# A change to a kernel

A Trainium2 kernel in Tile for eight cores. Each change is traced through the code before it is run; then its result is given, and at the end why.

## The inputs

From the reference program:

~~~python
kernel_name = 'mk_flamingo_gated_d1_seqx_r4_c52141'
~~~

The reference program's inputs, by name, type and shape, before any split over the cores:

~~~text
x: bfloat16 [8, 256, 512]
ctx_512: bfloat16 [8, 256, 128]
g_xattn: bfloat16 [1]
g_ffn: bfloat16 [1]
L0_ffn_gate_w: bfloat16 [1408, 512]
L0_ffn_up_w: bfloat16 [1408, 512]
L0_ffn_down_w: bfloat16 [512, 1408]
L0_ffn_gate_s: bfloat16 [1408]
L0_ffn_up_s: bfloat16 [1408]
L0_ffn_down_s: bfloat16 [512]
~~~

## The kernel

This version passes the check below.

~~~python
import concourse.bass as bass
from concourse import mybir
from concourse.libnrt import (
    PhysicalAddress,
    get_dma_mask_from_physical,
    logical_to_physical_core_id,
)
F32 = mybir.dt.float32
BF16 = mybir.dt.bfloat16
ALU = mybir.AluOpType
AF = mybir.ActivationFunctionType
ENG = mybir.EngineType
BRANCH = (ENG.PE, ENG.Activation, ENG.DVE, ENG.Pool, ENG.SP)
N_CORES = 8
GROUPS = [list(range(N_CORES))]
EPS = 1e-5
NT = 11
K_NORM2 = 170.0
def input_shard_spec():
    cores = ("core_a", "core_b", "hbm")
    return {
        "x": (cores, None, None),
        "ctx_512": (cores, None, None),
    }
def kernel(tc, ins, outs):
    nc = tc.nc
    x, ctx = ins["x"], ins["ctx_512"]
    gw, uw, dw = ins["L0_ffn_gate_w"], ins["L0_ffn_up_w"], ins["L0_ffn_down_w"]
    gs, us, ds = ins["L0_ffn_gate_s"], ins["L0_ffn_up_s"], ins["L0_ffn_down_s"]
    out = outs[0]
    with (
        tc.tile_pool(name="one", bufs=1) as one,
        tc.tile_pool(name="work", bufs=2) as work,
        tc.tile_pool(name="small", bufs=4) as small,
        tc.tile_pool(name="pp", bufs=3) as pp,
        tc.tile_pool(name="psc", bufs=2, space=bass.MemoryType.PSUM) as psc,
        tc.tile_pool(name="pgu", bufs=2, space=bass.MemoryType.PSUM) as pgu,
        tc.tile_pool(name="pm", bufs=2, space=bass.MemoryType.PSUM) as pm,
    ):
        x_sb = one.tile([128, 2, 512], BF16, name="x_sb")
        ctx_sb = one.tile([128, 2, 8, 16], BF16, name="ctx_sb")
        s_rows = one.tile([2 * NT, 128], BF16, name="s_rows")
        s_col = one.tile([128, 2 * NT], F32, name="s_col")
        h_col = one.tile([128, NT], F32, name="h_col")
        c_col = one.tile([128, NT], F32, name="c_col")
        ds_row = one.tile([128, 512], BF16, name="ds_row")
        ds_tg = one.tile([128, 512], BF16, name="ds_tg")
        g_t = one.tile([128, 4, NT * 128], BF16, name="g_t")
        u_t = one.tile([128, 4, NT * 128], BF16, name="u_t")
        d_t = one.tile([128, NT, 512], BF16, name="d_t")
        d_s = one.tile([128, NT, 512], BF16, name="d_s")
        g_in = one.tile([128, 2], BF16, name="g_in")
        tg_x = one.tile([128, 1], F32, name="tg_x")
        sq = one.tile([128, 16, 16], F32, name="sq")
        norm2 = one.tile([128, 16], F32, name="norm2")
        too_long = one.tile([128, 16], BF16, name="too_long")
        flag = one.tile([1, 1], mybir.dt.int32, name="flag")
        tg = one.tile([128, 2], F32, name="tg")
        ones = one.tile([128, 128], BF16, name="ones")
        ident = one.tile([128, 128], BF16, name="ident")
        neg_half = one.tile([128, 1], F32, name="neg_half")
        v_aug = one.tile([128, 2, 8, 17], BF16, name="v_aug")
        knat = one.tile([128, 2, 4 * 144], BF16, name="knat")
        km = one.tile([128, 4, 2, 128], BF16, name="km")
        recv = [
            one.tile([128, 8, n], BF16, name=f"recv{i}") for i, n in enumerate((512, 256, 256))
        ]
        class LayerNorm:
            def __init__(self, name, chunks):
                self.name, self.chunks = name, chunks
                self.st = small.tile([128, chunks, 6], F32, name=f"st_{name}", tag="st")
            def stats(self, i, src):
                nc.vector.bn_stats(self.st[:, i], src)
            def aggregate(self):
                self.mv = small.tile([128, 2], F32, name=f"mv_{self.name}", tag="mv")
                self.ve = small.tile([128, 1], F32, name=f"ve_{self.name}", tag="ve")
                nc.vector.bn_aggr(self.mv[:], self.st[:])
                nc.vector.tensor_scalar(self.ve[:], self.mv[:, 1:2], EPS, None, ALU.add)
            def rstd(self):
                self.rs = small.tile([128, 1], F32, name=f"rs_{self.name}", tag="rs")
                nc.gpsimd.tensor_tensor(self.rs[:], self.ve[:], neg_half[:], ALU.pow)
            def apply(self, dst, src):
                nc.vector.tensor_scalar(
                    dst, src, self.mv[:, 0:1], self.rs[:, 0:1], ALU.subtract, ALU.mult
                )
        kps, qt = {}, {}
        def bank(shape, dtype, name):
            whole = pm.tile([128, 512 if dtype == F32 else 1024], dtype, name=name, tag="m")
            n = 1
            for d in shape[1:]:
                n *= d
            flat = whole[0 : shape[0], 0:n]
            if len(shape) == 2:
                return flat
            dims = "abc"[: len(shape) - 1]
            sizes = {d: e for d, e in zip(dims[1:], shape[2:])}
            return flat.rearrange(f"p ({' '.join(dims)}) -> p {' '.join(dims)}", **sizes)
        def keys_transposed(half):
            kps[half] = bank([128, 2, 2, 128], BF16, f"kps{half}")
            for j in range(2):
                for t in range(2):
                    lo = 128 * (2 * half + j)
                    nc.tensor.transpose(kps[half][:, j, t], knat[:, t, lo : lo + 128], ident[:])
        sc_of, p_of, pv_of, x1_of, ln_of = {}, {}, {}, {}, {}
        def unit(i):
            return i // 8, (i % 8) // 2, i % 2
        def scores(i):
            s, j, t = unit(i)
            sc_of[i] = psc.tile([128, 2, 4, 128], F32, name=f"sc{i}", tag="sc")
            for h in range(2):
                rows = slice(64 * h, 64 * (h + 1))
                nc.tensor.matmul(
                    sc_of[i][:, h], lhsT=km[rows, j, t], rhs=qt[s][rows], start=True, stop=True
                )
        def exponent(i):
            p_of[i] = pp.tile([128, 2, 4, 128], BF16, name=f"p{i}", tag="p")
            nc.scalar.activation(p_of[i][:], sc_of[i][:], AF.Exp, scale=0.25)
        def values(i):
            s, j, t = unit(i)
            if t == 0:
                pv_of[s, j] = bank([128, 8, 17], F32, f"pv{s}{j}")
            for h in range(2):
                for g in range(4):
                    nc.tensor.matmul(
                        pv_of[s, j][:, 4 * h + g], lhsT=p_of[i][:, h, g],
                        rhs=v_aug[:, t, j + 4 * h], start=t == 0 and h == 0 and g == 0,
                        stop=t == 1, skip_group_check=True,
                    )
        def pair(t, j):
            return t.rearrange("p (h j e) -> p h j e", h=2, j=4)[:, :, j]
        def finalize(s, j):
            pv = pv_of[s, j]
            if j == 0:
                x1_of[s] = one.tile([128, 512], F32, name=f"x1_{s}")
                ln_of[s] = LayerNorm(f"f{s}", 8)
            rec = small.tile([128, 8, 1], F32, name=f"rec{s}{j}", tag="rec")
            nc.vector.reciprocal(rec[:], pv[:, :, 16:17])
            at = work.tile([128, 8, 16], F32, name=f"at{s}{j}", tag="at")
            nc.vector.tensor_tensor(
                at[:], pv[:, :, 0:16], rec[:].to_broadcast([128, 8, 16]), ALU.mult
            )
            nc.vector.scalar_tensor_tensor(
                pair(x1_of[s][:], j), at[:].rearrange("p (h g) d -> p h (g d)", h=2), tg_x[:],
                pair(x_sb[:, s], j), ALU.mult, ALU.add,
            )
            pair_stats(s, j)
        def pair_stats(s, j):
            for h in range(2):
                ln_of[s].stats(2 * j + h, pair(x1_of[s][:], j)[:, h])
        def subtract_max():
            q_half = one.tile([128, 2, 2, 4, 128], BF16, name="q_half")
            nc.vector.memset(q_half[:], 0.0)
            for s in range(2):
                for h in range(2):
                    rows = slice(64 * h, 64 * (h + 1))
                    nc.vector.tensor_copy(q_half[rows, s, h], qt[s][rows])
            pv = bank([128, 2, 17], F32, "pvx")
            with tc.For_i(0, 4, name="pairs") as j:
                for s, h, g0 in [(s, h, g0) for s in range(2) for h in range(2) for g0 in (0, 2)]:
                    sn = pgu.tile([128, 2, 256], F32, name=f"sn{s}{h}{g0}", tag="gu")
                    for n in range(2):
                        nc.tensor.matmul(
                            sn[:, n], lhsT=q_half[:, s, h, g0 + n],
                            rhs=km[:, bass.ds(j, 1)].rearrange("p c t k -> p (c t k)"),
                            start=True, stop=True,
                        )
                    top = small.tile([128, 2], F32, name=f"top{s}{h}{g0}", tag="top")
                    nc.vector.tensor_reduce(
                        out=top[:], in_=sn[:], axis=mybir.AxisListType.X, op=ALU.max
                    )
                    bias = small.tile([128, 2], F32, name=f"bias{s}{h}{g0}", tag="bias")
                    nc.vector.tensor_scalar(bias[:], top[:], -0.25, None, ALU.mult)
                    pn = work.tile([128, 2, 256], BF16, name=f"pn{s}{h}{g0}", tag="pn")
                    for n in range(2):
                        nc.scalar.activation(
                            pn[:, n], sn[:, n], AF.Exp, bias=bias[:, n : n + 1], scale=0.25
                        )
                    pt_ps = pgu.tile([128, 2, 2, 128], BF16, name=f"pt_ps{s}{h}{g0}", tag="gu")
                    for n in range(2):
                        for t in range(2):
                            nc.tensor.transpose(
                                pt_ps[:, n, t], pn[:, n, 128 * t : 128 * (t + 1)], ident[:]
                            )
                    pt = work.tile([128, 2, 2, 128], BF16, name=f"pt{s}{h}{g0}", tag="pt")
                    nc.vector.tensor_copy(pt[:], pt_ps[:])
                    for n in range(2):
                        for t in range(2):
                            nc.tensor.matmul(
                                pv[:, n], lhsT=pt[:, n, t],
                                rhs=v_aug[:, t, bass.ds(j + 4 * h, 1)].rearrange("p c e -> p (c e)"),
                                start=t == 0, stop=t == 1,
                            )
                    rec = small.tile([128, 2, 1], F32, name=f"recx{s}{h}{g0}", tag="recx")
                    nc.vector.reciprocal(rec[:], pv[:, :, 16:17])
                    at = work.tile([128, 2, 16], F32, name=f"atx{s}{h}{g0}", tag="atx")
                    nc.vector.tensor_tensor(
                        at[:], pv[:, :, 0:16], rec[:].to_broadcast([128, 2, 16]), ALU.mult
                    )
                    cols = x_sb[:, s, bass.ds(64 * j + (256 * h + 16 * g0), 32)]
                    nc.vector.scalar_tensor_tensor(
                        cols, at[:].rearrange("p h d -> p (h d)"), tg[:, 0:1], cols,
                        ALU.mult, ALU.add,
                    )
            for i in (11, 12):
                nc.scalar.activation(
                    sc_of[i][:].rearrange("p h g q -> p (h g q)"),
                    x_sb[:].rearrange("p s e -> p (s e)"), AF.Copy, scale=0.0,
                )
            nc.vector.memset(qt[1][:], 0.0)
            nc.vector.memset(tg_x[:], 0.0)
            nc.vector.memset(pv_of[1, 1], 1.0)
            for s, pairs in ((0, range(4)), (1, range(1))):
                for j in pairs:
                    nc.vector.tensor_copy(pair(x1_of[s][:], j), pair(x_sb[:, s], j))
                    pair_stats(s, j)
        zq = {}
        def queries_apply(s):
            zq[s] = work.tile([128, 4, 8, 16], BF16, name=f"zq{s}", tag="zq")
            src = x_sb[:, s].rearrange("p (c g d) -> p c g d", c=8, g=4)
            dst = zq[s][:].rearrange("p g c d -> p c g d")
            for g in (slice(0, 2), slice(2, 4)) if s == 0 else (slice(0, 4),):
                lns[s].apply(dst[:, :, g], src[:, :, g])
        def queries_transpose(s):
            qt[s] = one.tile([128, 4, 128], BF16, name=f"qt{s}")
            n = 2 if s == 0 else 4
            for g0 in range(0, 4, n):
                ps = pgu.tile([128, n, 128], BF16, name=f"qps{s}{g0}", tag="gu")
                for g in range(n):
                    nc.tensor.transpose(
                        ps[:, g], zq[s][:, g0 + g].rearrange("p c d -> p (c d)"), ident[:]
                    )
                nc.vector.tensor_copy(qt[s][:, g0 : g0 + n], ps[:])
        with tc.manual_schedule():
            nc.sync.dma_start(out=x_sb[:, 0], in_=x[0, 0:128, :])
            nc.scalar.dma_start(
                out=ctx_sb[:], in_=ctx[0].rearrange("(t p) (k d) -> p t k d", p=128, d=16)
            )
            nc.vector.memset(ones[:], 1.0)
            nc.vector.memset(neg_half[:], -0.5)
            nc.sync.dma_start(out=x_sb[:, 1], in_=x[0, 128:256, :])
            warm = small.tile([128, 1], F32, name="warm", tag="warm")
            nc.scalar.activation(warm[:], neg_half[:], AF.Exp)
            for i in range(3):
                lo, hi = 512 * i, min(512 * (i + 1), NT * 128)
                k0, k1 = 4 * i, min(4 * (i + 1), NT)
                nc.sync.dma_start_transpose(
                    out=d_t[:, k0:k1], in_=dw[:, 128 * k0 : 128 * k1]
                )
                for src, dst in ((gw, g_t), (uw, u_t)):
                    nc.sync.dma_start_transpose(out=dst[:, :, lo:hi], in_=src[lo:hi, :])
            nc.gpsimd.affine_select(
                out=ident[:], in_=ones[:], pattern=[[-1, 128]], compare_op=ALU.is_equal,
                fill=0.0, base=0, channel_multiplier=1,
            )
            for i, name in enumerate(("g_xattn", "g_ffn")):
                nc.gpsimd.dma_start(
                    out=g_in[:, i : i + 1],
                    in_=ins[name][:].unsqueeze(0).to_broadcast([128, 1]),
                )
            nc.gpsimd.dma_start(out=ds_row[:], in_=ds[:].unsqueeze(0).to_broadcast([128, 512]))
            for w, src in enumerate((gs, us)):
                nc.gpsimd.dma_start(
                    out=s_rows[NT * w : NT * (w + 1), :],
                    in_=src.rearrange("(k p) -> k p", p=128),
                )
            nc.vector.memset(knat[:], 0.0)
            nc.vector.memset(v_aug[:, :, :, 16:17], 1.0)
            heat = psc.tile([128, 4, 128], F32, name="heat", tag="sc")
            for i in range(6):
                nc.tensor.matmul(
                    heat[:], lhsT=ones[:], rhs=ones[:].unsqueeze(1).to_broadcast([128, 4, 128]),
                    start=True, stop=True,
                )
            lns = [LayerNorm(f"q{s}", 1) for s in range(2)]
            lns[0].stats(0, x_sb[:, 0])
            for h in range(2):
                nc.vector.tensor_copy(
                    knat[:].rearrange("p t (j e) -> p t j e", e=144)[:, :, :, 64 * h : 64 * h + 16],
                    ctx_sb[:, :, 4 * h : 4 * h + 4],
                )
            lns[0].aggregate()
            lns[0].rstd()
            nc.gpsimd.tensor_copy(v_aug[:, :, :, 0:16], ctx_sb[:])
            for half in range(2):
                keys_transposed(half)
                nc.scalar.copy(km[:, 2 * half : 2 * half + 2], kps[half])
            queries_apply(0)
            queries_transpose(0)
            scores(0)
            exponent(0)
            scores(1)
            nc.scalar.activation(tg[:], g_in[:], AF.Tanh)
            nc.gpsimd.tensor_copy(tg_x[:], tg[:, 0:1])
            nc.gpsimd.tensor_tensor(
                sq[:], ctx_sb[:].rearrange("p t k d -> p (t k) d"),
                ctx_sb[:].rearrange("p t k d -> p (t k) d"), ALU.mult,
            )
            lns[1].stats(0, x_sb[:, 1])
            lns[1].aggregate()
            lns[1].rstd()
            queries_apply(1)
            nc.gpsimd.tensor_scalar(ds_tg[:], ds_row[:], tg[:, 1:2], None, ALU.mult)
            def scale_down(k0, k1):
                for k in range(k0, k1):
                    nc.gpsimd.tensor_tensor(d_s[:, k], d_t[:, k], ds_tg[:], ALU.mult)
            scale_down(0, 5)
            for i in range(8):
                if i:
                    exponent(i)
                scores(i + 2)
                values(i)
                if i % 2:
                    finalize(*unit(i)[:2])
                if i == 2:
                    queries_transpose(1)
                if i == 3:
                    s_ps = pgu.tile([128, 2 * NT], BF16, name="s_ps", tag="gu")
                    nc.tensor.transpose(s_ps[:], s_rows[:], ident[0 : 2 * NT, 0 : 2 * NT])
                    nc.vector.tensor_copy(s_col[:], s_ps[:])
                    nc.vector.tensor_scalar(h_col[:], s_col[:, 0:NT], 0.5, None, ALU.mult)
                    nc.vector.tensor_tensor(c_col[:], h_col[:], s_col[:, NT:], ALU.mult)
                if i == 4:
                    nc.vector.tensor_reduce(
                        out=norm2[:], in_=sq[:], axis=mybir.AxisListType.X, op=ALU.add
                    )
                    nc.vector.tensor_scalar(too_long[:], norm2[:], K_NORM2, None, ALU.is_gt)
                if i == 6:
                    fl_ps = pgu.tile([1, 16], F32, name="fl_ps", tag="gu")
                    nc.tensor.matmul(
                        fl_ps[:], lhsT=ones[:, 0:1], rhs=too_long[:], start=True, stop=True
                    )
                    nc.vector.tensor_reduce(
                        out=flag[:], in_=fl_ps[:], axis=mybir.AxisListType.X, op=ALU.max
                    )
            def gate_up(w, k, b):
                return (g_t, u_t)[w][:, b, 128 * k : 128 * (k + 1)]
            groups = [(s, k, min(k + 2, NT)) for s in range(2) for k in range(0, NT, 2)]
            gu_of, zt_of, zf_of = {}, {}, {}
            hdn = [one.tile([128, NT, 128], BF16, name=f"hdn{s}") for s in range(2)]
            pieces = []
            halves = [slice(256 * n, 256 * (n + 1)) for n in range(2)]
            def normalize(s):
                zf_of[s] = work.tile([128, 512], BF16, name=f"zf{s}", tag="z")
                for cols in halves:
                    ln_of[s].apply(zf_of[s][:, cols], x1_of[s][:, cols])
            def transpose_z(s):
                if s not in zt_of:
                    zt_of[s] = one.tile([128, 4, 128], BF16, name=f"zt{s}")
                for n in range(2):
                    if s == 0:
                        ps = pgu.tile([128, 2, 128], BF16, name=f"zps{s}{n}", tag="gu")
                    else:
                        ps = bank([128, 2, 128], BF16, f"zps{s}{n}")
                    for b in range(2):
                        lo = 128 * (2 * n + b)
                        nc.tensor.transpose(ps[:, b], zf_of[s][:, lo : lo + 128], ident[:])
                    nc.vector.tensor_copy(zt_of[s][:, 2 * n : 2 * n + 2], ps[:])
            def multiply(n, only=None, redo=False):
                s, k0, k1 = groups[n]
                pool, tag = ((pgu, "gu"), (psc, "sc"))[n in (5, 6, 9, 10)]
                if only in (None, 0) and not redo:
                    gu_of[n] = pool.tile([128, 2, 2, 128], F32, name=f"gu{n}", tag=tag)
                for k in range(k0, k1) if only is None else (k0 + only,):
                    for w in range(2):
                        for b in range(4):
                            nc.tensor.matmul(
                                gu_of[n][:, w, k - k0], lhsT=gate_up(w, k, b),
                                rhs=zt_of[s][:, b], start=b == 0, stop=b == 3,
                            )
            def gate(n):
                s, k0, k1 = groups[n]
                th = small.tile([128, 2, 128], F32, name=f"th{n}", tag="th")
                for k in range(k0, k1):
                    nc.scalar.activation(
                        th[:, k - k0], gu_of[n][:, 0, k - k0], AF.Tanh, scale=h_col[:, k : k + 1]
                    )
                w = k1 - k0
                nc.vector.scalar_tensor_tensor(
                    th[:, 0:w], th[:, 0:w], 1.0, gu_of[n][:, 0, 0:w], ALU.add, ALU.mult
                )
                for k in range(k0, k1):
                    nc.vector.scalar_tensor_tensor(
                        hdn[s][:, k], th[:, k - k0], c_col[:, k : k + 1],
                        gu_of[n][:, 1, k - k0], ALU.mult, ALU.mult,
                    )
            def project(s, lo, hi):
                yo = bank([128, hi - lo], F32, f"yo{s}{lo}")
                for k in range(NT):
                    nc.tensor.matmul(
                        yo, lhsT=hdn[s][:, k], rhs=d_s[:, k, lo:hi],
                        start=k == 0, stop=k == NT - 1,
                    )
                o = one.tile([128, hi - lo], BF16, name=f"o{s}{lo}")
                nc.vector.tensor_tensor(o[:], yo, x1_of[s][:, lo:hi], ALU.add)
                pieces.append((s, lo, hi, o))
            ln_of[0].aggregate()
            ln_of[0].rstd()
            scale_down(5, 10)
            normalize(0)
            for i in range(8, 16):
                exponent(i)
                if i >= 13:
                    gate(i - 13)
                if i >= 11:
                    multiply(i - 11)
                if i + 2 < 16:
                    scores(i + 2)
                if i == 9:
                    unsafe = nc.values_load(flag[:], engines=BRANCH, min_val=0, max_val=128)
                values(i)
                if i == 10:
                    transpose_z(0)
                    with tc.If(unsafe > 0, name="long_keys"):
                        subtract_max()
                        ln_of[0].aggregate()
                        ln_of[0].rstd()
                        normalize(0)
                        transpose_z(0)
                if i % 2:
                    finalize(*unit(i)[:2])
            ln_of[1].aggregate()
            ln_of[1].rstd()
            scale_down(10, NT)
            gate(3)
            multiply(5)
            normalize(1)
            gate(4)
            transpose_z(1)
            gate(5)
            multiply(6)
            project(0, 0, 512)
            for n in range(6, 12):
                if n + 1 < 12:
                    multiply(n + 1)
                gate(n)
            project(1, 0, 256)
            project(1, 256, 512)
            with tc.collective(
                replica_groups=GROUPS, shared_outs=[r[:] for r in recv], sems=6
            ) as cc:
                for arm in tc.SwitchCoreId([ENG.Pool, ENG.SP, ENG.Activation], n=256):
                    r = arm.logical % N_CORES
                    base = arm.logical - r
                    par = arm.node_id_4
                    me = arm.pa.phys
                    def phys(q):
                        return logical_to_physical_core_id(base + q, par, trn_type="TRN2")
                    ph0 = phys(0)
                    pa0 = PhysicalAddress.from_phys(ph0, node_id=par)
                    groups = ((1, 4), (4, 8))
                    if r == 0:
                        cc.wait_entry_barrier(synchronizes=[t[:] for t in recv])
                    for i, (s, lo, hi, o) in enumerate(pieces):
                        if r:
                            cc.remote_dma(
                                recv[i][:, r], o[:], remote_sem=cc.sems[2 * i + (r >= 4)],
                                pid=pa0.pnc, routing_id=pa0.rid,
                                dma_engine_mask=get_dma_mask_from_physical(me, ph0),
                            )
                            continue
                        dst = out[:, 128 * s : 128 * (s + 1), lo:hi].rearrange("r p e -> p r e")
                        nc.sync.dma_start(out=dst[:, 0], in_=o[:])
                        for j, (r0, r1) in enumerate(groups):
                            total = sum(
                                get_dma_mask_from_physical(phys(q), ph0).bit_count()
                                for q in range(r0, r1)
                            )
                            cc.wait_inc(cc.sems[2 * i + j], total, acquire=[recv[i][:, r0:r1]])
                            queue = nc.scalar if i and j else nc.sync
                            queue.dma_start(out=dst[:, r0:r1], in_=recv[i][:, r0:r1])
~~~

## The check

Each version is built for the chip and then run in the instruction-level simulator with its race detector on. The run must end, and the outputs must be finite and agree with the reference within bounds. A version can fail by a data race, a semaphore race, a deadlock, NaN or inf, wrong values, a read of memory that it has not written, or a refusal by the build. The simulator fills memory that was never written with NaN and refuses most reads of bytes that still belong to an earlier tile. Tile gives a tile its slot at its first write; tiles of one tag take their slots in the order in which the code first writes them, while other ready work may be reordered; a deadlock over slots is found when the kernel is built.

## Change 1, to the kernel above

~~~diff
--- before.py
+++ after.py
@@ -208,11 +208,11 @@
                 )
             nc.vector.memset(qt[1][:], 0.0)
             nc.vector.memset(tg_x[:], 0.0)
+            nc.vector.memset(pv_of[1, 0], 1.0)
             nc.vector.memset(pv_of[1, 1], 1.0)
-            for s, pairs in ((0, range(4)), (1, range(1))):
-                for j in pairs:
-                    nc.vector.tensor_copy(pair(x1_of[s][:], j), pair(x_sb[:, s], j))
-                    pair_stats(s, j)
+            for j in range(4):
+                nc.vector.tensor_copy(pair(x1_of[0][:], j), pair(x_sb[:, 0], j))
+                pair_stats(0, j)
         zq = {}
         def queries_apply(s):
             zq[s] = work.tile([128, 4, 8, 16], BF16, name=f"zq{s}", tag="zq")
@@ -304,6 +304,10 @@
                 for k in range(k0, k1):
                     nc.gpsimd.tensor_tensor(d_s[:, k], d_t[:, k], ds_tg[:], ALU.mult)
             scale_down(0, 5)
+            nc.vector.tensor_reduce(
+                out=norm2[:], in_=sq[:], axis=mybir.AxisListType.X, op=ALU.add
+            )
+            nc.vector.tensor_scalar(too_long[:], norm2[:], K_NORM2, None, ALU.is_gt)
             for i in range(8):
                 if i:
                     exponent(i)
@@ -319,12 +323,7 @@
                     nc.vector.tensor_copy(s_col[:], s_ps[:])
                     nc.vector.tensor_scalar(h_col[:], s_col[:, 0:NT], 0.5, None, ALU.mult)
                     nc.vector.tensor_tensor(c_col[:], h_col[:], s_col[:, NT:], ALU.mult)
-                if i == 4:
-                    nc.vector.tensor_reduce(
-                        out=norm2[:], in_=sq[:], axis=mybir.AxisListType.X, op=ALU.add
-                    )
-                    nc.vector.tensor_scalar(too_long[:], norm2[:], K_NORM2, None, ALU.is_gt)
-                if i == 6:
+                if i == 3:
                     fl_ps = pgu.tile([1, 16], F32, name="fl_ps", tag="gu")
                     nc.tensor.matmul(
                         fl_ps[:], lhsT=ones[:, 0:1], rhs=too_long[:], start=True, stop=True
@@ -357,7 +356,7 @@
                     nc.vector.tensor_copy(zt_of[s][:, 2 * n : 2 * n + 2], ps[:])
             def multiply(n, only=None, redo=False):
                 s, k0, k1 = groups[n]
-                pool, tag = ((pgu, "gu"), (psc, "sc"))[n in (5, 6, 9, 10)]
+                pool, tag = ((pgu, "gu"), (psc, "sc"))[n in (3, 4, 7, 8, 11)]
                 if only in (None, 0) and not redo:
                     gu_of[n] = pool.tile([128, 2, 2, 128], F32, name=f"gu{n}", tag=tag)
                 for k in range(k0, k1) if only is None else (k0 + only,):
@@ -369,6 +368,19 @@
                             )
             def gate(n):
                 s, k0, k1 = groups[n]
+                if s:
+                    si = small.tile([128, 2, 128], F32, name=f"si{n}", tag="th")
+                    for k in range(k0, k1):
+                        nc.scalar.activation(
+                            si[:, k - k0], gu_of[n][:, 0, k - k0], AF.Silu,
+                            scale=s_col[:, k : k + 1],
+                        )
+                    for k in range(k0, k1):
+                        nc.vector.scalar_tensor_tensor(
+                            hdn[s][:, k], si[:, k - k0], s_col[:, NT + k : NT + k + 1],
+                            gu_of[n][:, 1, k - k0], ALU.mult, ALU.mult,
+                        )
+                    return
                 th = small.tile([128, 2, 128], F32, name=f"th{n}", tag="th")
                 for k in range(k0, k1):
                     nc.scalar.activation(
@@ -399,10 +411,8 @@
             normalize(0)
             for i in range(8, 16):
                 exponent(i)
-                if i >= 13:
-                    gate(i - 13)
-                if i >= 11:
-                    multiply(i - 11)
+                if i in (13, 15):
+                    gate((i - 13) // 2)
                 if i + 2 < 16:
                     scores(i + 2)
                 if i == 9:
@@ -416,16 +426,23 @@
                         ln_of[0].rstd()
                         normalize(0)
                         transpose_z(0)
-                if i % 2:
-                    finalize(*unit(i)[:2])
+                    finalize(1, 0)
+                if i >= 11:
+                    multiply((i - 11) // 2, (i - 11) % 2)
+                    if i % 2:
+                        finalize(*unit(i)[:2])
+            multiply(2, 1)
             ln_of[1].aggregate()
             ln_of[1].rstd()
             scale_down(10, NT)
+            multiply(3)
+            gate(2)
+            multiply(4)
+            normalize(1)
             gate(3)
             multiply(5)
-            normalize(1)
+            transpose_z(1)
             gate(4)
-            transpose_z(1)
             gate(5)
             multiply(6)
             project(0, 0, 512)
~~~

### Trace

1. The diff, hunk by hunk.
 - `subtract_max`: adds `nc.vector.memset(pv_of[1, 0], 1.0)`. The loop over `((0, range(4)), (1, range(1)))` becomes one over `x1_of[0]` only.
 - After `scale_down(0, 5)`: `norm2` and `too_long` are computed earlier.
 - `fl_ps` (pgu, tag "gu") moves from i == 6 to i == 3.
 - `multiply`: the psc set changes from (5, 6, 9, 10) to (3, 4, 7, 8, 11).
 - `gate`: for s = 1, a Silu path with tile `si` under tag "th".
 - Loop 8..15: gates at 13 and 15. Multiplies run in halves from i = 11.
 - `finalize(1, 0)` moves from the end of i = 9 to i = 10, after the `tc.If`. Other finalizes stay at odd i from 11.
 - Tail: a new order of `multiply`, `gate`, `normalize(1)`, `transpose_z(1)`.

2. `memset(pv_of[1, 0], 1.0)`. The view is fp32 [128, 8, 17] in PSUM, and VectorE may write 4-byte dtypes there. `unit(8)` = (1, 0, 0), so `values(8)` binds `pv_of[1, 0]`, and `values(9)` (t = 1) closes its sums. The key exists when `subtract_max` is traced at i = 10. Column 16 becomes 1.0, so the later reciprocal is finite. The operand is legal.

3. `x1_of[1]` is created in `finalize(1, 0)` when j == 0. That call now follows the If, and the branch no longer names `x1_of[1]` or `ln_of[1]`. `x1_of[0]` was finished at i = 7. Its eight stats slots are rewritten by `pair_stats(0, j)` for j = 0..3. On the long-key path `finalize(1, 0)` yields at × `tg_x` (0.0) + the updated `x_sb`, which is the wanted x1. No missing value here.

4. Early norm. `sq` is written by `nc.gpsimd.tensor_tensor(sq[:], ...)` in code before the reduce, and Tile adds the wait. `too_long` is ready before the i = 3 matmul. The "gu" order is qps10 (i = 2), s_ps, fl_ps (i = 3). s_ps is read by its copy into `s_col` before any further tile asks for a slot, and fl_ps is read by the reduce into `flag`. `values_load` stays at i = 9. These close.

5. Where does the moved `finalize(1, 0)` leave the pm slots? `pm` has bufs=2 and one tag "m"; every `bank(...)` takes one. First writes in code order: kps0, kps1, pv00, pv01, pv02, pv03, pv10 (i = 8), pv11 (i = 10), then pvx in the branch.
 - i = 8: `exponent(8)`, `scores(10)`, `values(8)`. pv10 takes the slot of pv02, whose finalize ran at i = 5. pv03 was finalized at i = 7.
 - i = 9: `values(9)` writes pv10 again. Formerly `finalize(1, 0)` ended this trip and was the last access to pv10. Now `if i >= 11:` excludes it, so pv10 stays live.
 - i = 10: `values(10)`, `unit(10)` = (1, 1, 0), binds pv11 and its first matmul takes the second slot, that of pv03. Both slots are held.
 - Still i = 10: `transpose_z(0)` uses `pgu` for s = 0, so nothing in pm changes. Then the If opens and `subtract_max()` runs.

6. In the branch `pv = bank([128, 2, 17], F32, "pvx")` asks for a third "m" tile. Its first write is `nc.tensor.matmul(pv[:, n], lhsT=pt[:, n, t], ...)`, inside `For_i`. Could pv10 be released by then? Its remaining accesses are `nc.vector.memset(pv_of[1, 0], 1.0)`, after the pairs loop in the same branch, and the reads in `finalize(1, 0)`: `nc.vector.reciprocal(rec[:], pv[:, :, 16:17])` and the `tensor_tensor` on `pv[:, :, 0:16]`. The finalize line is indented under `if i == 10:` but outside the `with tc.If`, so it comes after the whole block.

7. Could pv11 give way instead? It has its memset in the branch, the matmuls of `values(11)` and `finalize(1, 1)` at i = 11. It is later still.

8. Could reordering rescue it? An If block is scheduled as one unit, and outside instructions cannot be interleaved into it. Moving `finalize(1, 0)` ahead would not free the slot either: pv10's memset is itself inside the branch, behind the `For_i` that contains pvx's first write, and its reads of `pv_of[1, 0]` must follow that memset. So pvx waits for a release that waits for instructions behind pvx. The cycle does not depend on the runtime value of `unsafe`, since slots are assigned at build.

9. Could pm have spare room? psc holds two tiles of 2·4·128·4 = 4096 bytes, four banks; pgu two banks; pm two banks. All eight are used, and bufs=2 limits the tag anyway.

10. Remaining "gu" and "sc" uses. Halves: i = 11 (0,0), 12 (0,1), 13 (1,0), 14 (1,1), 15 (2,0), then `multiply(2, 1)`. gu2 needs gu0's slot, and `gate(0)` ran at 13. In the tail, gu3 and gu4 take sc14 and sc15, whose exponents are done; gu5 follows `gate(1)`; gu6 follows `gate(2)`; gu7 follows `gate(3)`; gu8 follows `gate(4)`. In the last loop, gu10 follows `gate(6)` and gu11 follows `gate(7)`. No second cycle.

11. Silu path. Silu(g·gs)·us·u equals 0.5·gs·us·g·(1 + tanh(0.5·gs·g))·u, the old formula with `c_col`. `s_col[:, NT + k : NT + k + 1]` is fp32 and written at i = 3. `si` has the shape of `th`. For the stt, one PSUM tensor input is used. k1 − k0 = 1 for n = 11 touches only index 0. Sound.

12. Weighing. The arithmetic and the new tile rotation for `gu` hold. The one fault is certain on every schedule: in pool `pm`, pv10 and pv11 are both live when pvx first needs a slot, and pv10's last accesses lie behind pvx. The forecast is a deadlock over slots, found when the kernel is built.

Verdict before the run: it deadlocks (chance of passing: 3 in 100).

### Result

The version deadlocked.

~~~text
concourse.bass_interp.DeadlockException: Deadlock detected!
Tile pvx_478 (needed by I-479, BassTileLoopBlock from kernel.py::158) is waiting for a slot of tag 'm' of pool 'pm' (bufs=2); all of that tag's slots are held by pv10_412, pv11_453.
If the tiles on a line above must be live at the same time, raise bufs= for their tag or give some of them another tag.
Core 0, ins I-699, InstActivation from kernel.py::205 deadlocked waiting for instruction I-646, InstTensorScalarPtr from kernel.py::200 to complete in instruction I-699
Core 0, ins I-699, InstActivation from kernel.py::205 deadlocked waiting for instruction I-672, InstTensorScalarPtr from kernel.py::200 to complete in instruction I-699
Core 0, ins I-699, InstActivation from kernel.py::205 deadlocked waiting for instruction I-479, BassTileLoopBlock from kernel.py::158 to start in instruction I-699
Core 0, ins I-700, InstActivation from kernels/tile_own_e
~~~

## Trying a fix

Steps 5 and 6 found this: pvx_478, needed by loop block I-479, waits while pv10_412 and pv11_453 hold both "m" slots. A repair must give the branch its accumulator without a third slot; pv10's sums are discarded there anyway. The message is cut at the end.

~~~diff
--- before.py
+++ after.py
@@ -155,5 +155,5 @@
                     rows = slice(64 * h, 64 * (h + 1))
                     nc.vector.tensor_copy(q_half[rows, s, h], qt[s][rows])
-            pv = bank([128, 2, 17], F32, "pvx")
+            pv = pv_of[1, 0][:, 0:2]
             with tc.For_i(0, 4, name="pairs") as j:
                 for s, h, g0 in [(s, h, g0) for s in range(2) for h in range(2) for g0 in (0, 2)]:
~~~

The branch now accumulates in the first two entries of pv10, whose groups closed in values(9), so tag "m" asks for no third slot. The later memset makes all eight entries 1.0 before finalize(1, 0) reads them, and tg_x is then zero. Each branch group begins with start, so old sums do not enter. pv12 can take pv10's slot after finalize. The remaining risk is an error hidden behind the build, such as one in the Silu path. Chance of passing: 85 in 100.

The patched version passed the check.

The run confirms that the build finds slots and that the outputs pass with the whole change in place; the patched version was not run on a chip. The patch cures the fault and keeps every part of the change. It gives up only a separate accumulator for the branch. The run does not single out the Silu path or the early norm, and it does not show whether its inputs took the long-key branch.

## Why change 1 failed

A tag of `bufs=2` can serve a third tile only after the last access to one of the two that hold its slots. That rule comes from the message and the code.

Before the change, `finalize(1, 0)` at the end of trip 9 was the last access to pv10, and the branch named only `pv_of[1, 1]` of the two. One slot was therefore free for pvx. The change adds a memset of pv10 in the branch, after the loop that first writes pvx, and moves the reads of pv10 behind the whole branch. pv11 is in use until trip 11, so neither slot comes free for pvx.

On a chip. The build stops while the instructions are being ordered, so no program exists and nothing reaches a chip.

The trace in hindsight. The forecast was right, by the real cause. Steps 5 and 6 decided it, and steps 7 and 8 showed that neither holder can leave first. Step 10's claim of no second cycle in "gu" and "sc", and the data path of steps 2 to 4, fit the patched version, which passed with the same lines. That the long-key branch gives right values was shown by neither result.

To carry over. When a tile's last access moves past the first write of another tile of the same tag, count the tiles of that tag that are live at that write, branch-only tiles included, against `bufs`.
